# A change to a kernel

A Trainium2 kernel in raw Bass. Each change is traced through the code before it is run; then its result is given, and at the end why.

## The inputs

From the reference program:

~~~python
kernel_name = 'mk_vit_tower_postln_d1_tok_img768_r4_d5e3ba'
~~~

The reference program's inputs, by name, type and shape:

~~~text
x: float32 [64, 3, 96, 96]
L0_tok_W: float32 [192, 768]
L0_tok_b: float32 [192]
L0_attn_w_qkv: float32 [192, 576]
L0_attn_w_proj: float32 [192, 192]
L0_attn_b_proj: float32 [192]
L0_attn_temperature: float32 [12, 1, 1]
L0_ffn_input_ids: int32 [1, 512]
L0_ffn_gate_w: float32 [192, 8]
L0_ffn_gate_bias: float32 [8]
L0_ffn_w1: float32 [8, 192, 768]
L0_ffn_w2: float32 [8, 768, 192]
L0_ffn_w3: float32 [8, 192, 768]
L0_ffn_w1s: float32 [192, 768]
L0_ffn_w2s: float32 [768, 192]
L0_ffn_w3s: float32 [192, 768]
~~~

## The kernel

This version passes the check below. Parts that the changes do not touch are left out, as marked.

~~~python
from contextlib import ExitStack
import numpy as np
import concourse.bass as bass
from concourse import mybir
ALU = mybir.AluOpType
ACT = mybir.ActivationFunctionType
AX = mybir.AxisListType
F32 = mybir.dt.float32
F16 = mybir.dt.float16
I32 = mybir.dt.int32
IMAGES, CHAN, SIDE, PATCH = 64, 3, 96, 16
GRID = SIDE // PATCH
N = GRID * GRID
TOKENS = IMAGES * N
D_IN = CHAN * PATCH * PATCH
C = 192
# ... lines 17 to 19 left out
HH = 3
TRIPLES = HEADS // HH
RT = 64 + HH * HD
ROWS = HH * N
G = 8
GT = G * N
GROUPS = IMAGES // G
TM = 96
GTILES = GT // TM
E, I = 8, 768
IC = I // 128
XT = 128
SHT = TOKENS // XT
RTILES = (2 * TOKENS + E * (XT - 1)) // XT
ALLT = SHT + RTILES
SH1 = 12
# ... lines 36 to 40 left out
C1 = 128
C2 = C - C1
UPW = 2 * I
DNW = IC * C
STW = 2 * UPW + DNW
TAIL, MAIN, DOWN = 0, UPW, 2 * UPW
MAIN_LO, DOWN_LO = STW, STW + UPW
WF = STW + UPW + DNW
XS = 1024.0
HS = 256.0
WS = 2.0 ** 14
SILU_S, CLIP_HI, CLIP_LO, H_S, Y_S = range(5)
# ... lines 53 to 60 stand in the diff
        out[name] = (at, at + width)
        at += width
    return out, at
PAR, PAR_W = _columns([
    ("wtok", KI * C), ("wq", 2 * 2 * RT), ("wk", 2 * 2 * RT), ("wv", 2 * C), ("wproj", 2 * C),
    ("btok", 2), ("bproj", 2), ("wgate", 2 * E), ("temp", TRIPLES), ("gbias", E)])
TOK_W = PAR["wtok"][1]
WARM = 16
# ... lines 69 to 75 stand in the diff
    def sem(name):
        return ctx.enter_context(nc.semaphore(name))
    with ctx:
        W16 = sb("W16", [128, (E + 1) * WF], F16)
        stage = sb("stage", [128, STW])
        mains = stage[:, MAIN:STW], W16[:, E * WF:(E + 1) * WF].bitcast(F32)[:, 0:UPW + DNW]
        par = sb("par", [128, PAR_W])
# ... lines 83 to 87 left out
        shc = sb("shc", [128, NSC])
# ... lines 89 to 96 left out
        ones16 = sb("ones16", [128, XT], F16)
        before16 = sb("before16", [128, XT], F16)
# ... lines 99 to 105 stand in the diff
        fmv = sb("fmv", [128, SHT, 2])
        fve = sb("fve", [128, SHT])
        frs = sb("frs", [128, SHT])
        A_SIZES = [("xin", (128, KI, GT)), ("hT", (HC, 2, G, 64)), ("qblk", (RT, 2, G, ROWS)), ("kT", (RT, 2, 2, GT)),
                   ("vv", (128, 4, C)), ("h0b", (HC, 2, GT)), ("S0", (ROWS, 16, 64)), ("S1", (ROWS, 16, 64)),
                   ("PT0", (128, 2, TRIPLES * ROWS)), ("PT1", (128, 2, TRIPLES * ROWS)), ("oT", (RT, 2, GT)),
                   ("tmask", (ROWS, 2, 2, N)), ("h1T", (HC, GTILES, 2, TM)), ("smax", (ROWS, 2, 16)),
                   ("ssum", (ROWS, 2, 16)), ("h1g", (TM, GTILES, C)), ("stats", (TM, GTILES, 6)),
# ... lines 114 to 120 stand in the diff
            names = [f"d{i}" for i in range(len(shape))]
            return v.rearrange(f"p ({' '.join(names)}) -> p {' '.join(names)}", **dict(zip(names, shape)))
        a_at, at = {}, 0
        A = {}
        zero = arena[:, arena_w:arena_w + HW]
        for name, shape in A_SIZES:
# ... lines 127 to 130 left out
        xin, hT, qblk, kT, h0b, vv, oT, tmask, h1T = (A[n] for n in ("xin", "hT", "qblk", "kT", "h0b", "vv", "oT",
                                                                     "tmask", "h1T"))
        S, PT = [A["S0"], A["S1"]], [A["PT0"], A["PT1"]]
        smax, ssum, h1g, stats, mv, veps, rstd, ntemp = (A[n] for n in ("smax", "ssum", "h1g", "stats", "mv", "veps",
                                                                        "rstd", "ntemp"))
        def over(name, offset, shape, dt=F32):
# ... lines 137 to 154 stand in the diff
        def routing(at, *shape):
            return view(par[:, at:at + int(np.prod(shape))], shape)
# ... lines 157 to 163 stand in the diff
        logits_last = bank[5][0:TM, 400:400 + GTILES * E]
        wtotal_last = bank[6][:, 256:257]
# ... lines 166 to 168 left out
        def K(name):
            a, b = CON[name]
            return con[:, a:b]
# ... lines 172 to 175 left out
        wproj = P("wproj").rearrange("p (t n) -> p t n", t=2)
        wgate = P("wgate").rearrange("p (c n) -> p c n", c=2)
        ident = K("ident")
# ... lines 179 to 185 left out
        s_tok = sem("tok_done")
        s_hT = sem("hT_ready")
        s_h0b = sem("h0b_ready")
# ... lines 189 to 207 left out
        s_h1 = sem("h1_ready")
        s_h1o = sem("h1_out")
# ... lines 210 to 236 left out
        s_cntr = sem("counts_read")
        s_pos = sem("positions_ready")
        s_h1in = [sem(f"h1_in{q}") for q in range(3)]
        s_wgt = sem("choice_weights")
# ... lines 241 to 254 stand in the diff
        s_y = sem("y_read")
        s_yo = [sem(f"y_out{i}") for i in range(2)]
        s_shc = sem("shared_scales")
        s_wy = sem("slot_scales")
# ... lines 259 to 271 left out
        def wait_apart(eng, signal, count):
            count = count if isinstance(count, int) else eng.compute_val(count)
            eng.wait_ge(s_par, 32)
            eng.wait_ge(signal, count)
# ... lines 276 to 282 stand in the diff
                lo += 1
# ... lines 284 to 291 left out
        BATCHES = [(0, 6), (6, 12), (12, 18)]
        LATE = SHT - 2
        NORMS = [(0, 6), (6, 12), (12, LATE), (LATE, SHT)]
# ... lines 295 to 301 stand in the diff
        @block.sync
        def _(sp):
            def load_group(g):
                sp.dma_start(xin, xT[:, :, bass.ds(g * GT, GT)].rearrange("c p n -> p c n")).then_inc(s_xin, 16)
            def load_main(e, odd):
                sp.dma_start(mains[odd], w_all[bass.ds(e, 1), :, MAIN:STW]
                             .rearrange("o p n -> p (o n)")).then_inc(s_wmain[odd], 16)
            def load_tail(e):
                sp.dma_start(stage[:, TAIL:MAIN], w_all[bass.ds(e, 1), :, TAIL:MAIN]
                             .rearrange("o p n -> p (o n)")).then_inc(s_wtail, 16)
            def zero_rows(tile, tiles):
                sp.dma_start(dbuf[bass.ds(tile * XT, tiles * XT), :].rearrange("(t p) n -> p t n", p=128),
                             zero.rearrange("p (o n) -> p o n", o=1).to_broadcast([128, tiles, HW])
                             ).then_inc(s_zfill, 16)
            def store_group(g):
# ... lines 317 to 322 stand in the diff
                             rout[:, :, :, :].rearrange("p t w e -> p t (w e)")).then_inc(s_rco, 16)
            sp.dma_start(par[:, 0:TOK_W], params[:, 0:TOK_W]).then_inc(s_wtok, 16)
            load_group(0)
            sp.dma_start(par[:, TOK_W:PAR_W], params[:, TOK_W:PAR_W]).then_inc(s_par, 16)
            sp.dma_start(con[:, :], consts).then_inc(s_par, 16)
# ... lines 328 to 334 left out
            def group(g, odd, load=True, choice=True, store=True, main=True):
                if load:
                    sp.wait_ge(s_tok, g * 2 + 4)
                    load_group(g + 2)
                wait_apart(sp, s_wlo, g * 2 + 1)
                load_tail(g + 1)
                if main:
                    wait_apart(sp, s_wlo, g * 2 + 2)
                    load_main(g + 2, odd)
# ... lines 344 to 349 stand in the diff
            with sp.Fori(0, 2) as it:
                group(it * 2 + 1, 1)
# ... lines 352 to 419 stand in the diff
                    sp.wait_ge(s_fn, q + 1)
                else:
                    sp.wait_ge(s_fnl, 1)
                sp.dma_start(out[lo * XT:hi * XT, :].rearrange("(k p) n -> p k n", p=XT),
                             acc[:, lo:hi, :]).then_inc(s_fo, 16)
            sp.wait_ge(s_fo, 16 * len(NORMS))
        @block.tensor
        def _(pe):
# ... lines 428 to 544 left out
            def weights_sum(e, o):
# ... lines 546 to 548 left out
                                  skip_group_check=True)
# ... lines 550 to 556 stand in the diff
                for d in range(1, SHT + 1):
                    n = (SHT - d) * E if d > 1 else SE - E
                    if d > 1:
                        n += E
# ... lines 561 to 577 stand in the diff
                            pe.wait_ge(s_sg if k == 0 else s_up, i * 2 + n - 1)
                        col = k * I + n * (I // 2)
                        parts = ((0, 0, MAIN), (0, 0, MAIN_LO), (1, 0, MAIN), (0, 1, TAIL), (1, 1, TAIL))
                        for z, (lo, tail, at) in enumerate(parts):
                            m = pe.matmul(bank[2 * k + n][:, 0:I // 2], xT16[:, b, lo, tail, :],
                                          W16[:, bass.ds(off + at + col, I // 2)],
                                          start=(z == 0), stop=(z == len(parts) - 1))
# ... lines 585 to 591 stand in the diff
                    weights_sum(E, wtotal_last)
                for ic in range(IC):
# ... lines 594 to 597 left out
            def shared(i):
# ... lines 599 to 608 stand in the diff
                if not (isinstance(i, int) and i < 2):
                    D(i - 2, b, prev(i - 2), summing)
# ... lines 611 to 623 left out
            def group(g, start=False, last=False):
                scores(g, 0, None if last else embed(g + 1, 0))
                if not start:
                    router_T(g - 1)
                scores(g, 1, None if last else embed(g + 1, 1), routing=not start)
                probsT(g, 0)
                if not last:
                    project(g + 1, 0)
                heads(g, 0)
                if not last:
                    project(g + 1, 1)
                probsT(g, 1)
                if not last:
                    values(g + 1, (0,))
                heads(g, 1)
                if not last:
# ... lines 640 to 655 stand in the diff
                step(i, i % 2, shared, shared, counting=(i == COUNT_AT), summing=(i == COUNT_AT + 1))
# ... lines 657 to 661 left out
            tiles_from(pe, SH1 + 2, SH2, lambda i, b: step(i, b, expert_of, expert_of))
# ... lines 663 to 669 stand in the diff
        def _(act):
            AC = nc.scalar
            def hT_out(g, parts=(0, 1)):
                if not first(g) and 0 in parts:
                    act.wait_ge(s_h0b, g)
                for mt in parts:
                    act.wait_ge(s_tok, g * 2 + mt + 1)
                    AC.activation(hT[:, mt, :, 0:N], bank[mt][0:HC, 0:GT].rearrange("p (b n) -> p b n", b=G),
                                  ACT.Identity, bias=P("btok")[0:HC, mt:mt + 1]).then_inc(s_hT, 1)
            def q_out(g):
                for tp in range(2):
                    act.wait_ge(s_qk, g * 4 + 1 + tp)
                    for hh in range(HH):
                        m = AC.activation(qblk[:, tp].rearrange("p b (h n) -> p h b n", h=HH)[:, hh],
                                          bank[tp][0:RT, 0:GT].rearrange("p (b n) -> p b n", b=G), ACT.Copy,
                                          scale=K("qmask")[0:RT, hh:hh + 1])
# ... lines 686 to 736 left out
            def group(g, odd, start=False, last=False):
                if not start:
                    h1T_out(g - 1)
                if not last:
                    hT_out(g + 1, (0,))
                exps(g, 0)
                weights_hi(g, odd, (0,))
                if not last:
                    hT_out(g + 1, (1,))
                if not start:
                    logits_out(g - 1)
                weights_hi(g, odd, (1,))
                exps(g, 1)
                probsT_out(g, 0)
                if not last:
                    q_out(g + 1)
                if not start:
                    softplus_ln(g - 1)
                probsT_out(g, 1)
                if not last:
                    k_out(g + 1)
                    v_out(g + 1)
                    weights_squares(g + 1, 1 - odd)
            def scale(i, c):
# ... lines 761 to 770 stand in the diff
                        act.wait_ge(s_h, i * 2 + n - 1)
# ... lines 772 to 783 stand in the diff
                    act.wait_ge(s_yo[b], (i - (SH1 + b)) * 8)
                act.wait_ge(s_wy, i - (SH1 - 1))
                wait_apart(act, s_yd, i + 1)
                AC.activation(yy[:, b, :], bank[6][:, 0:C], ACT.Copy,
                              scale=slot_ys[:, bass.ds(i - SH1, 1)]).then_inc(s_y, 1)
            def final_norm(q):
                lo, hi = NORMS[q]
                act.wait_ge(s_fnm, q + 1)
                for k in range(lo, hi):
# ... lines 793 to 803 stand in the diff
            q_out(0)
# ... lines 805 to 809 left out
            with act.Fori(0, 2) as it:
                group(it * 2 + 2, 0)
# ... lines 812 to 824 stand in the diff
# ... lines 825 to 837 left out
            for i in (SH2, SH2 + 1):
# ... lines 839 to 845 stand in the diff
        def _(dve):
# ... lines 847 to 888 left out
            def norm(g, between):
                for t in range(GTILES):
                    dve.wait_ge(s_pj, g * GTILES + min(2 * (t // 2) + 2, GTILES))
                    V.bn_stats(stats[:, t, :], bank[6 + t // 2][0:TM, (t % 2) * C:(t % 2 + 1) * C]).then_inc(s_st, 1)
                    between()
                for t in range(GTILES):
                    wait_apart(dve, s_st, g * GTILES + t + 1)
                    V.bn_aggr(mv[:, t, :], stats[:, t, :]).then_inc(s_ag, 1)
                    between()
                dve.wait_ge(s_ag, g * GTILES + GTILES)
                V.tensor_scalar(veps, mv[:, :, 1], EPS, None, ALU.add).then_inc(s_var, 1)
                between(3)
                dve.wait_ge(s_rstd, g + 1)
                if not first(g):
                    dve.wait_ge(s_h1o, g * 16)
                    dve.wait_ge(s_hTd, g * 2)
# ... lines 905 to 910 stand in the diff
                    dve.wait_ge(s_rg, g * ROUTE_G + n[0])
                def step(ins):
                    n[0] += 1
                    ins.then_inc(s_rg, 1)
# ... lines 915 to 986 left out
            def weights_lo_main(e, odd):
                dve.wait_ge(s_whi, e * 2 + 1)
                V.scalar_tensor_tensor(out=W16[:, bass.ds(e * WF + STW, UPW + DNW)], in0=mains[odd],
                                       scalar=wscale[:, 0:1], in1=W16[:, bass.ds(e * WF + MAIN, UPW + DNW)],
                                       op0=ALU.mult, op1=ALU.subtract).then_inc(s_wlo, 1)
# ... lines 992 to 996 left out
            def scale_columns(cols, r, q, done):
# ... lines 998 to 1001 left out
                V.tensor_scalar(cols(Y_S), r, 1.0 / (HS * WS), None, ALU.mult).then_inc(done, 1)
            def group(g, odd, start=False, last=False):
                steps = iter(()) if start else choice(g - 1)
                def between(count=1):
                    for _ in range(count):
# ... lines 1007 to 1012 stand in the diff
                normalise(g, 1)
                heads_out(g, 0)
# ... lines 1015 to 1036 stand in the diff
                    if not first(i):
                        dve.wait_ge(s_hlo, i * 2 + n - 1)
                    dve.wait_ge(s_ud, i * 4 + 2 * n + 2)
                    V.tensor_scalar(up[:, part], bank[2 + n][:, 0:I // 2], hi, lo, ALU.min, ALU.max).then_inc(s_up, 1)
                    dve.wait_ge(s_up, i * 2 + n + 1)
                    dve.wait_ge(s_sg, i * 2 + n + 1)
                    V.scalar_tensor_tensor(out=up[:, part], in0=sg[:, part], scalar=SILU_LIMIT, in1=up[:, part],
                                           op0=ALU.min, op1=ALU.mult).then_inc(s_h, 1)
            def y_add(i, t):
                dve.wait_ge(s_yd, i + 1)
                V.scalar_tensor_tensor(out=acc[:, bass.ds(t, 1), :].rearrange("p o n -> p (o n)"), in0=bank[6][:, 0:C],
# ... lines 1048 to 1063 stand in the diff
            dve.wait_ge(s_ntemp, 1)
            for tp in range(2):
                for j in range(2):
                    t = 2 * tp + j
                    V.tensor_scalar(tmask[:, j, tp, :], K("eye")[0:ROWS], ntemp[:, t:t + 1], 1.0,
                                    ALU.mult, ALU.add).then_inc(s_ntemp, 1)
# ... lines 1070 to 1136 left out
            def weights_of_choices():
# ... lines 1138 to 1140 left out
                link(V.tensor_tensor(posf[0], wgt[:, 0, :], wgt[:, 1, :], ALU.add))
# ... lines 1142 to 1165 stand in the diff
                    weights_of_choices()
# ... lines 1167 to 1170 left out
                y_add(i - 2, i - 2)
# ... lines 1172 to 1177 stand in the diff
            dve.wait_ge(s_pos, 2)
# ... lines 1179 to 1182 left out
            def finish(q):
                lo, hi = NORMS[q]
                rows = acc[:, lo:hi, :]
# ... lines 1186 to 1198 left out
            def mean_rstd(q):
                lo, hi = NORMS[q]
                dve.wait_ge(s_fr, q + 1)
                V.scalar_tensor_tensor(out=fnm[:, lo:hi], in0=fmv[:, lo:hi, 0], scalar=-1.0, in1=frs[:, lo:hi],
                                       op0=ALU.mult, op1=ALU.mult).then_inc(s_fnm, 1)
            def last_norm():
                lo, hi = NORMS[-1]
                dve.wait_ge(s_fr, len(NORMS))
                for k in range(lo, hi):
                    m = V.tensor_scalar(acc[:, k, :], acc[:, k, :], fmv[:, k, 0:1], frs[:, k:k + 1],
# ... lines 1209 to 1215 stand in the diff
            dve.wait_ge(s_hy, 1)
# ... lines 1217 to 1226 left out
        def _(pool):
            PO = nc.gpsimd
# ... lines 1229 to 1248 left out
            def normalise(g, h):
                pool.wait_ge(s_sr, g * 2 + h + 1)
                s = S[h][:, :, 0:N]
                PO.tensor_tensor(s, s, ssum[:, h, :].rearrange("p (s o) -> p s o", o=1).to_broadcast([ROWS, 16, N]),
                                 ALU.mult).then_inc(s_pn[h], 1)
            def scores_sqrt(g):
                pool.wait_ge(s_rg, g * ROUTE_G + ROUTE_GS)
                if not first(g):
# ... lines 1257 to 1262 stand in the diff
                    scores_sqrt(g - 1)
                pool.wait_ge(s_var, g + 1)
# ... lines 1265 to 1270 stand in the diff
            with pool.Fori(2, GROUPS - 1) as g:
# ... lines 1272 to 1274 left out
            pool.wait_ge(s_rc, GROUPS)
# ... lines 1276 to 1278 left out
            pool.wait_ge(s_rco, 16 * (GROUPS - 1))
            pool.wait_ge(s_pj, GROUPS * GTILES)
# ... lines 1281 to 1287 stand in the diff
            def dispatch(r):
# ... lines 1289 to 1300 stand in the diff
            second_choice(0)
# ... lines 1302 to 1304 left out
            def store_slots(t):
                if t > 0:
                    pool.wait_ge(s_yo[(t - 1) % 2], 16 * ((t - 1) // 2 + 1))
                pool.wait_ge(s_y, SH1 + t + 1)
                PO.indirect_dma_start(ybuf[:, :], bass.IndirectOffsetOnAxis(ap=slot[:, t, 0:1].bitcast(I32), axis=0),
# ... lines 1310 to 1316 stand in the diff
                    store_slots(t - 1)
            store_slots(RTILES - 1)
            def add_chosen(lo, hi, signal):
                PO.tensor_tensor(fin[:, lo:hi, 0, :], fin[:, lo:hi, 0, :], fin[:, lo:hi, 1, :],
                                 ALU.add).then_inc(signal, 1)
# ... lines 1322 to 1325 left out
            for b in range(2):
                pool.wait_ge(s_yo[b], 16 * ((RTILES + 1 - b) // 2))
# ... lines 1328 to 1331 left out
                             ).then_inc(s_f[q], 16)
# ... lines 1333 to 1339 stand in the diff
                    pool.wait_ge(s_f[q], 16)
# ... lines 1341 to 1357 left out
def kernel(x, L0_tok_W, L0_tok_b, L0_attn_w_qkv, L0_attn_w_proj, L0_attn_b_proj, L0_attn_temperature,
# ... lines 1359 to 1366 left out
    params = _pack(PAR, PAR_W, 128, {
        "wtok": _chunks(f(L0_tok_W).T, 128),
        "wq": _chunks(_triples(qkv[:, 0:C]), HC),
        "wk": _chunks(_triples(qkv[:, C:2 * C]), HC),
        "wv": _chunks(qkv[:, 2 * C:], HC),
        "wproj": np.moveaxis(_triples(f(L0_attn_w_proj).T), 0, 2).transpose(1, 0, 2),
# ... lines 1373 to 1382 left out
    consts = _pack(CON, CON_W, 128, {
        "ident": np.eye(128, dtype=np.float32),
        "before": np.triu(np.ones((XT, XT), np.float32), 1),
        "eye": np.tile(np.eye(N, dtype=np.float32), (HH, 1)),
        "qmask": own * np.float32(SCALE),
        "omask": own,
# ... lines 1389 to 1407 left out
    aps = {n: nc.dram_tensor(n, a.shape, F32, kind="ExternalInput").ap() for n, a in arrays.items()}
# ... lines 1409 to 1417 stand in the diff
~~~

## The check

Each version is built for the chip and then run in the instruction-level simulator with its race detector on. The run must end, and the outputs must be finite and agree with the reference within bounds. A version can fail by a data race, a semaphore race, a deadlock, NaN or inf, wrong values, a read of memory that it has not written, or a refusal by the build. The simulator fills memory that was never written with NaN and refuses most reads of bytes that still belong to an earlier tile.

## Change 1, to the kernel above

~~~diff
--- before.py
+++ after.py
@@ -53,8 +53,10 @@
 NSC = 5
 ROUTE_G = 20
 ROUTE_GS = 9
-HW = C + 2
-ROW_ID, ROW_W = C, C + 1
+HX = 4 * C1
+DX = HX + 16
+HW = DX // 2
+ROW_ID, ROW_W = HX // 2, HX // 2 + 1
 def _columns(fields):
     at, out = 0, {}
     for name, width in fields:
@@ -69,7 +71,7 @@
 CON, CON_W = _columns([
     ("ident", 128), ("before", XT), ("eye", N), ("qmask", HH), ("omask", HH), ("rank8", E),
     ("rowid", SHT), ("padid", 1), ("steps", SHT), ("tileno", RTILES), ("upto", E * E), ("below", E * E)])
-def build_program(nc, xT, params, consts, w_all, out, xbuf, dbuf, ybuf, rbuf):
+def build_program(nc, xT, params, consts, w_all, out, xbuf, xb16, dbuf, ybuf, rbuf):
     ctx = ExitStack()
     def sb(name, shape, dt=F32):
         return ctx.enter_context(nc.sbuf_tensor(name, shape, dt))
@@ -99,7 +101,7 @@
         both = sb("both", [128, SHT * E], F16)
         pos = sb("pos", [XT, 2, SHT], I32)
         wgt = sb("wgt", [XT, 2, SHT])
-        slot = sb("slot", [XT, RTILES, 2])
+        slot_raw = sb("slot", [XT, RTILES * 2])
         slot_ys = sb("slot_ys", [XT, RTILES])
         fnm = sb("fnm", [128, SHT])
         fstats = sb("fstats", [128, SHT, 6])
@@ -114,7 +116,9 @@
                    ("mv", (TM, GTILES, 2)), ("veps", (TM, GTILES)), ("rstd", (TM, GTILES)), ("ntemp", (ROWS, TRIPLES))]
         arena_w = sum(int(np.prod(s[1:])) for _, s in A_SIZES)
         B_FROM = sum(int(np.prod(dict(A_SIZES)[n][1:])) for n in ("xin", "hT", "qblk", "kT"))
-        arena = sb("arena", [128, max(arena_w + HW, B_FROM + SHT * (HW + C))])
+        F_SIZES = [("xT16", 4 * XT), ("hhT1", I), ("sg", I), ("hhT0", I), ("up", I), ("hsp0", I), ("yy", 2 * C)]
+        H_FROM = sum(n for _, n in F_SIZES)
+        arena = sb("arena", [128, max(arena_w + HW, H_FROM + SHT * (HW + C))])
         def view(v, shape):
             if len(shape) == 1:
                 return v
@@ -137,18 +141,27 @@
             n = int(np.prod(shape)) * (2 if dt == F16 else 4) // 4
             v = arena[:, a_at[name] + offset:a_at[name] + offset + n]
             return view(v.bitcast(F16) if dt == F16 else v, shape)
-        xt = over("xin", 0, (2, 2 * C1))
-        xT16 = over("xin", 4 * C1, (2, 2, 2, XT), F16)
-        sg = over("hT", 64, (I,))
-        up = over("qblk", 0, (I,))
-        hsp = over("qblk", I, (2, 2, I // 2), F16)
-        yy = over("kT", 0, (2, C))
-        hhT = [over("kT", 2 * C, (2, 2, IC // 2, XT), F16), over("xin", 8 * C1, (2, 2, IC // 2, XT), F16)]
-        h1 = over("vv", 0, (SHT, HW))
-        h1_id = over("vv", 0, (SHT * HW,)).bitcast(I32).rearrange("p (k n) -> p k n", n=HW)[:, :, ROW_ID]
-        acc = over("vv", SHT * HW, (SHT, C))
-        assert a_at["vv"] == B_FROM and 2 * C + IC * XT <= a_at["vv"] - a_at["kT"]
-        assert 8 * C1 + IC * XT <= a_at["hT"] + 64 and 64 + I <= a_at["qblk"] - a_at["hT"]
+        f_at = dict(zip([n for n, _ in F_SIZES], np.cumsum([0] + [n for _, n in F_SIZES]).tolist()))
+        def front(name, shape, dt=F32):
+            at = f_at[name]
+            v = arena[:, at:at + dict(F_SIZES)[name]]
+            return view(v.bitcast(F16) if dt == F16 else v, shape)
+        PSP = 1536
+        xT16 = front("xT16", (2, 2, 2, XT), F16)
+        sg, up = front("sg", (I,)), front("up", (I,))
+        hsp = [front("hsp0", (2, 2, I // 2), F16), view(par[:, PSP:PSP + I].bitcast(F16), (2, 2, I // 2))]
+        assert PSP + I <= PAR["wproj"][0]
+        yy = front("yy", (2, C))
+        hhT = [front(f"hhT{b}", (2, 2, IC // 2, XT), F16) for b in range(2)]
+        h16_raw = arena[:, H_FROM:H_FROM + SHT * HW]
+        h16 = view(h16_raw.bitcast(F16), (SHT, DX))
+        h16_id = view(h16_raw.bitcast(I32), (SHT, HW))[:, :, ROW_ID]
+        h16_w = view(h16_raw, (SHT, HW))[:, :, ROW_W]
+        h16_pad = view(h16_raw, (SHT, HW))[:, :, ROW_W + 1:HW]
+        h1 = acc = view(arena[:, H_FROM + SHT * HW:H_FROM + SHT * (HW + C)], (SHT, C))
+        assert H_FROM <= B_FROM
+        h16g = view(W16[0:TM, E * WF + 2 * (UPW + DNW):(E + 1) * WF], (GTILES, HX))
+        slot = view(slot_raw[:, :], (RTILES, 2))
         assert 2 * WF == SHT * 2 * C * 2
         fin = view(W16[:, WF:3 * WF].bitcast(F32), (SHT, 2, C))
         SE = SHT * E
@@ -157,7 +170,7 @@
         R3 = routing(0, SHT, 3, E)
         own_at = 3 * SE
         small_at = 9 * SE
-        assert small_at + 3 * RTILES + 2 * SHT + 5 * E <= PAR["btok"][0] and RTILES * E <= 3 * SE
+        assert small_at + 3 * RTILES + 2 * SHT + 5 * E <= PSP and RTILES * E <= 3 * SE
         bank = [ctx.enter_context(nc.psum_tensor(f"bank{i}", [128, 512], F32)) for i in range(8)]
         wtotal = bank[5][:, 500:501]
         logits = bank[4][0:TM, 440:440 + GTILES * E]
@@ -241,14 +254,16 @@
         s_mark = sem("second_choice_marked")
         s_scat = [sem(f"rows_dispatched{r}") for r in range(4)]
         s_xl = [sem(f"x_in{i}") for i in range(2)]
-        s_xd = sem("x_transposed")
-        s_xh = sem("x_hi")
-        s_xT = sem("x_lo")
         s_ud = sem("up_done")
         s_sg = sem("silu_ready")
         s_up = sem("up_clipped")
         s_h = sem("h_ready")
-        s_hT16 = [sem(f"h_transposed{q}") for q in range(2)]
+        s_hT16 = [[sem(f"h_transposed{b}{q}") for q in range(2)] for b in range(2)]
+        s_h16h = sem("rows_hi")
+        s_h16 = sem("rows_split")
+        s_x16o = sem("split_rows_out")
+        s_x16in = [sem(f"split_rows_in{q}") for q in range(3)]
+        s_sl = [sem(f"slots_in{b}") for b in range(2)]
         s_hhi = sem("h_hi")
         s_hlo = sem("h_lo")
         s_yd = sem("y_done")
@@ -276,7 +291,7 @@
         def first(i):
             return isinstance(i, int) and i == 0
         def x_landed(i, b):
-            return (i - b) * 24 + 48
+            return (i - b) * 8 + 16
         def tiles_from(eng, lo, hi, body):
             if lo % 2:
                 body(lo, 1)
@@ -295,7 +310,7 @@
         RUNS = [(0, 0, 9), (0, 9, SHT), (1, 0, 9), (1, 9, SHT)]
         EMBED_AFTER = (1, 2, 4, 5, 6, 7)
         ROUTER_AFTER = (4, 5, 7)
-        COUNT_AT = 3
+        COUNT_AT = 4
         WEIGHTS_AT = COUNT_AT + 2
         STRAIGHT = SH1
         block = ctx.enter_context(nc.Block())
@@ -317,6 +332,10 @@
                 sp.wait_ge(s_h1, g * GTILES + GTILES)
                 sp.dma_start(xbuf[bass.ds(g * GT, GT), :].rearrange("(t p) n -> p t n", p=TM),
                              h1g).then_inc(s_h1o, 16)
+            def store_split(g):
+                sp.wait_ge(s_h16, g + 1)
+                sp.dma_start(xb16[bass.ds(g * GT, GT), :].rearrange("(t p) n -> p t n", p=TM),
+                             h16g).then_inc(s_x16o, 16)
             def store_choice(g):
                 sp.wait_ge(s_rc, g + 1)
                 sp.dma_start(rbuf[bass.ds(g * GT, GT), :].rearrange("(t p) n -> p t n", p=TM),
@@ -344,6 +363,8 @@
                 if choice:
                     zero_rows((g - 1) * ZPART, ZPART)
                     store_choice(g - 1)
+                if choice:
+                    store_split(g - 1)
                 if store:
                     store_group(g)
             group(0, 0, choice=False)
@@ -352,68 +373,76 @@
                 group(it * 2 + 2, 0)
             group(5, 1)
             group(GROUPS - 2, 0, load=False)
-            def load_x(row, b):
-                for at, a, n in ((0, 0, C1), (C1, C1, C2), (C, C1, C2)):
-                    sp.dma_start(xt[:, b, at:at + n], xbuf[bass.ds(row, XT), a:a + n]).then_inc(s_xl[b], 16)
-            def load_slots(t, b):
-                sp.dma_start(xt[:, b, 0:C], dbuf[bass.ds(t * XT, XT), 0:C]).then_inc(s_xl[b], 16)
-                sp.dma_start(xt[:, b, C:2 * C1], dbuf[bass.ds(t * XT, XT), C1:C]).then_inc(s_xl[b], 16)
-                sp.dma_start(slot[:, bass.ds(t, 1), :], dbuf[bass.ds(t * XT, XT), C:HW]
-                             .rearrange("p (o n) -> p o n", o=1)).then_inc(s_xl[b], 16)
-            sp.wait_ge(s_tok, 2 * GROUPS)
-            sp.wait_ge(s_h1o, 16 * (GROUPS - 1))
-            load_x(0, 0)
-            load_x(XT, 1)
-            group(GROUPS - 1, 1, load=False, store=False, choice=False, main=False)
-            def load_h1(q):
-                lo, hi = BATCHES[q]
-                sp.dma_start(h1[:, lo:hi, 0:C], xbuf[lo * XT:hi * XT, :].rearrange("(k p) n -> p k n", p=XT)
-                             ).then_inc(s_h1in[q], 16)
-            sp.wait_ge(s_xd, 1)
-            load_x(2 * XT, 0)
-            store_group(GROUPS - 1)
-            store_choice(GROUPS - 2)
-            sp.wait_ge(s_xd, 2)
-            load_x(3 * XT, 1)
+            def turn_x(n, b, rows):
+                if not (isinstance(n, int) and n < 2):
+                    wait_apart(sp, s_ud, n * 4 - 4)
+                sp.dma_start_transpose(xT16[:, b].rearrange("p z c n -> p (z c) n"), rows).then_inc(s_xl[b], 16)
+            def shared_rows(n):
+                return xb16[bass.ds(n * XT, XT), :]
             def turn_h(i, b):
                 for q in range(2):
                     if q == 0 and not (isinstance(i, int) and i < 2):
                         wait_apart(sp, s_yd, i - 1)
                     wait_apart(sp, s_hlo, i * 2 + q + 1)
                     sp.dma_start_transpose(hhT[b][:, q].rearrange("p z c n -> p (z c) n"),
-                                           hsp[:, q].rearrange("p z n -> p (z n)")).then_inc(s_hT16[q], 16)
+                                           hsp[b][:, q].rearrange("p z n -> p (z n)")).then_inc(s_hT16[b][q], 16)
+            def load_h1(q):
+                lo, hi = BATCHES[q]
+                sp.dma_start(h1[:, lo:hi, :], xbuf[lo * XT:hi * XT, :].rearrange("(k p) n -> p k n", p=XT)
+                             ).then_inc(s_h1in[q], 16)
+            def load_split(q):
+                lo, hi = BATCHES[q]
+                sp.dma_start(h16[:, lo:hi, 0:HX], xb16[lo * XT:hi * XT, :].rearrange("(k p) n -> p k n", p=XT)
+                             ).then_inc(s_x16in[q], 16)
+            sp.wait_ge(s_tok, 2 * GROUPS)
+            store_split(GROUPS - 2)
+            sp.wait_ge(s_x16o, 16 * (GROUPS - 1))
+            turn_x(0, 0, shared_rows(0))
+            turn_x(1, 1, shared_rows(1))
+            group(GROUPS - 1, 1, load=False, store=False, choice=False, main=False)
+            store_group(GROUPS - 1)
+            store_choice(GROUPS - 2)
             sp.wait_ge(s_h1o, 16 * GROUPS)
             sp.wait_ge(s_lgr, GROUPS)
             sp.wait_ge(s_pj, GROUPS * GTILES)
+            load_split(0)
+            load_split(1)
+            turn_x(2, 0, shared_rows(2))
+            turn_h(0, 0)
+            store_split(GROUPS - 1)
             load_h1(0)
-            turn_h(0, 0)
-            sp.wait_ge(s_xd, 3)
-            load_x(4 * XT, 0)
+            turn_x(3, 1, shared_rows(3))
+            turn_h(1, 1)
+            sp.wait_ge(s_x16o, 16 * GROUPS)
+            load_split(2)
+            turn_x(4, 0, shared_rows(4))
+            turn_h(2, 0)
             load_h1(1)
-            turn_h(1, 1)
-            sp.wait_ge(s_xd, 4)
-            load_x(5 * XT, 1)
+            turn_x(5, 1, shared_rows(5))
+            turn_h(3, 1)
             load_h1(2)
-            turn_h(2, 0)
             def next_x(skipped):
                 def body(n, b):
-                    sp.wait_ge(s_xd, n - 1)
-                    load_x((n - skipped) * XT, b)
-                    turn_h(n - 3, 1 - b)
+                    turn_x(n, b, shared_rows(n - skipped))
+                    turn_h(n - 2, b)
                 return body
+            def load_slots(t, b):
+                turn_x(t + SH1, b, dbuf[bass.ds(t * XT, XT), 0:HX // 2].bitcast(F16))
+                if not (isinstance(t, int) and t < 2):
+                    wait_apart(sp, s_wy, t - 1)
+                sp.dma_start(slot[:, bass.ds(t, 1), :], dbuf[bass.ds(t * XT, XT), ROW_ID:ROW_W + 1]
+                             .rearrange("p (o n) -> p o n", o=1)).then_inc(s_sl[b], 16)
             def next_slots(n, b):
-                sp.wait_ge(s_xd, n - 1)
                 load_slots(n - SH1, b)
-                turn_h(n - 3, 1 - b)
+                turn_h(n - 2, b)
             tiles_from(sp, 6, SH1, next_x(0))
-            turn_h(SH1 - 3, (SH1 - 3) % 2)
+            turn_h(SH1 - 2, SH1 % 2)
             for (c, lo, hi), done in zip(RUNS, s_scat):
                 sp.wait_ge(done, 16 * (hi - lo))
-            sp.wait_ge(s_xd, SH1 - 1)
             load_slots(0, SH1 % 2)
             tiles_from(sp, SH1 + 1, SH2, next_slots)
             tiles_from(sp, SH2, ALLT, next_x(RTILES))
-            for i in range(ALLT - 3, ALLT):
+            for i in range(ALLT - 2, ALLT):
                 turn_h(i, i % 2)
             for q, (lo, hi) in enumerate(NORMS):
                 if hi < SHT:
@@ -550,7 +579,6 @@
                 m.then_inc(s_wM, 1)
             def counts(i):
                 pe.wait_ge(s_both, 1)
-                pe.wait_ge(s_xT, i + 2)
                 o = bank[7][:, 2 * XT:2 * XT + SE + E]
                 pe.matmul(o[:, 0:SE], before16[:, :], both[:, :], start=True, stop=False, skip_group_check=True)
                 pe.matmul(o[:, SE:], ones16[:, :], both[:, SE - E:], start=False, stop=False, skip_group_check=True)
@@ -561,17 +589,8 @@
                     m = pe.matmul(o[:, d * E:d * E + n], ones16[:, :], both[:, 0:n], start=False, stop=(d == SHT),
                                   skip_group_check=True)
                 m.then_inc(s_cnt, 1)
-            def X(i, b):
-                pe.wait_ge(s_xl[b], x_landed(i, b))
-                if not first(i):
-                    pe.wait_ge(s_xT, i)
-                if isinstance(i, int) and i == COUNT_AT + 2:
-                    pe.wait_ge(s_cntr, 1)
-                for c in range(2):
-                    m = pe.transpose(bank[7][:, c * XT:(c + 1) * XT], xt[:, b, c * C1:(c + 1) * C1], ident)
-                m.then_inc(s_xd, 1)
             def U(i, b, off):
-                pe.wait_ge(s_xT, i + 1)
+                wait_apart(pe, s_xl[b], x_landed(i, b))
                 for n in range(2):
                     for k in range(2):
                         if not first(i):
@@ -585,7 +604,7 @@
                         m.then_inc(s_ud, 1)
             def D(i, b, off, summing=False):
                 for q in range(2):
-                    pe.wait_ge(s_hT16[q], i * 16 + 16)
+                    pe.wait_ge(s_hT16[b][q], (i - b) * 8 + 16)
                 if not first(i):
                     pe.wait_ge(s_y, i)
                 if summing:
@@ -599,10 +618,8 @@
                 return 0
             def expert_of(i):
                 return pe.value_load(tile_w[0:1, bass.ds(i - SH1, 1)], min_val=0, max_val=E * WF)
-            def step(i, b, prev, cur, more=True, counting=False, summing=False):
+            def step(i, b, prev, cur, counting=False, summing=False):
                 cur = cur(i)
-                if more:
-                    X(i + 1, 1 - b)
                 U(i, b, cur)
                 if counting:
                     counts(i)
@@ -640,16 +657,13 @@
                     values(g + 1, (1,))
                     pe.wait_ge(s_k, g * 4 + 8)
                 else:
-                    X(0, 0)
-                    pe.wait_ge(s_xT, 1)
+                    U(0, 0, 0)
                 proj(g)
             group(0, start=True)
             with pe.Fori(1, GROUPS - 1) as g:
                 group(g)
             group(GROUPS - 1, last=True)
-            U(0, 0, 0)
             router_T(GROUPS - 1, 4)
-            X(1, 1)
             for t in range(GTILES):
                 router_tile(GROUPS - 1, t, logits_last, None)
             for i in range(1, COUNT_AT + 2):
@@ -663,7 +677,7 @@
             for i in (SH2, SH2 + 1):
                 step(i, i % 2, expert_of, shared)
             tiles_from(pe, SH2 + 2, ALLT - 1, lambda i, b: step(i, b, shared, shared))
-            step(ALLT - 1, (ALLT - 1) % 2, shared, shared, more=False)
+            step(ALLT - 1, (ALLT - 1) % 2, shared, shared)
             for i in (ALLT - 2, ALLT - 1):
                 D(i, i % 2, 0)
         @block.scalar
@@ -761,10 +775,6 @@
                 if isinstance(i, int) and (i < SH1 or i >= SH2):
                     return shc[:, c:c + 1]
                 return sct[:, c, bass.ds(i - SH1, 1)]
-            def x_hi(i, b):
-                act.wait_ge(s_xd, i + 1)
-                AC.activation(xT16[:, b, 0, :, :], bank[7][:, 0:2 * XT].rearrange("p (c n) -> p c n", c=2),
-                              ACT.Copy, scale=XS).then_inc(s_xh, 1)
             def silu(i, col):
                 for n in range(2):
                     if not first(i):
@@ -772,12 +782,12 @@
                     wait_apart(act, s_ud, i * 4 + 2 * n + 1)
                     AC.activation(sg[:, n * (I // 2):(n + 1) * (I // 2)], bank[n][:, 0:I // 2], ACT.Silu,
                                   scale=col).then_inc(s_sg, 1)
-            def h_hi(i, col):
+            def h_hi(i, b, col):
                 for q in range(2):
-                    if not first(i):
-                        act.wait_ge(s_hT16[q], i * 16)
+                    if not (isinstance(i, int) and i < 2):
+                        act.wait_ge(s_hT16[b][q], (i - b) * 8)
                     wait_apart(act, s_h, i * 2 + q + 1)
-                    AC.activation(hsp[:, q, 0, :], up[:, q * (I // 2):(q + 1) * (I // 2)], ACT.Copy,
+                    AC.activation(hsp[b][:, q, 0, :], up[:, q * (I // 2):(q + 1) * (I // 2)], ACT.Copy,
                                   scale=col).then_inc(s_hhi, 1)
             def y_out(i, b, reused=True):
                 if reused:
@@ -793,11 +803,9 @@
                     m = AC.activation(acc[:, k, :], acc[:, k, :], ACT.Identity, scale=frs[:, k:k + 1],
                                       bias=fnm[:, k:k + 1])
                 m.then_inc(s_fn, 1)
-            def step(i, b, cur, more=True):
-                if more:
-                    x_hi(i + 1, 1 - b)
+            def step(i, b, cur):
                 silu(i, scale(i, SILU_S) if cur else shc[:, SILU_S:SILU_S + 1])
-                h_hi(i, scale(i, H_S) if cur else shc[:, H_S:H_S + 1])
+                h_hi(i, b, scale(i, H_S) if cur else shc[:, H_S:H_S + 1])
             act.wait_ge(s_par, 32)
             act.wait_ge(s_zero, 1)
             hT_out(0)
@@ -812,13 +820,12 @@
                 group(it * 2 + 3, 1)
             group(6, 0)
             group(GROUPS - 1, 1, last=True)
-            x_hi(0, 0)
             act.wait_ge(s_shc, 1)
+            act.wait_ge(s_h0b, GROUPS)
             silu(0, shc[:, SILU_S:SILU_S + 1])
             h1T_out(GROUPS - 1, 4)
-            x_hi(1, 1)
             logits_out(GROUPS - 1, logits_last)
-            h_hi(0, shc[:, H_S:H_S + 1])
+            h_hi(0, 0, shc[:, H_S:H_S + 1])
             softplus_ln(GROUPS - 1)
             for i in range(1, WEIGHTS_AT):
                 if i == COUNT_AT:
@@ -839,7 +846,7 @@
                 step(i, i % 2, False)
                 y_out(i - 2, i % 2)
             tiles_from(act, SH2 + 2, ALLT - 1, lambda i, b: step(i, b, False))
-            step(ALLT - 1, (ALLT - 1) % 2, False, more=False)
+            step(ALLT - 1, (ALLT - 1) % 2, False)
             for q in range(len(NORMS) - 1):
                 final_norm(q)
         @block.vector
@@ -905,6 +912,12 @@
                 for t in range(GTILES):
                     V.tensor_scalar(h1g[:, t, :], bank[6 + t // 2][0:TM, (t % 2) * C:(t % 2 + 1) * C],
                                     mv[:, t, 0:1], rstd[:, t:t + 1], ALU.subtract, ALU.mult).then_inc(s_h1, 1)
+            def split_lo(g):
+                wait_apart(dve, s_h16h, g + 1)
+                for at, a in ((2 * C1, 0), (2 * C1 + C, C1)):
+                    m = V.scalar_tensor_tensor(out=h16g[:, :, at:at + C - a], in0=h1g[:, :, a:C], scalar=XS,
+                                               in1=h16g[:, :, a:C], op0=ALU.mult, op1=ALU.subtract)
+                m.then_inc(s_h16, 1)
             def choice(g):
                 n = [0]
                 def before():
@@ -1007,6 +1020,8 @@
                         next(steps, None)
                 mask_max(g, 0)
                 weights_scale(g, wtotal)
+                if not start:
+                    split_lo(g - 1)
                 sums(g, 0)
                 mask_max(g, 1)
                 sums(g, 1)
@@ -1015,22 +1030,19 @@
                 weights_lo_tail(g)
                 between(9)
                 heads_out(g, 1)
-                weights_lo_main(g, odd)
+                if not last:
+                    weights_lo_main(g, odd)
+                norm(g, between)
                 if last:
-                    x_lo(0, 0)
-                norm(g, between)
+                    split_lo(g)
                 between(ROUTE_G)
             def scale(i, c):
                 return sct[:, c, bass.ds(i - SH1, 1)]
-            def x_lo(i, b):
-                dve.wait_ge(s_xh, i + 1)
-                V.scalar_tensor_tensor(out=xT16[:, b, 1, :, :], in0=bank[7][:, 0:2 * XT].rearrange("p (c n) -> p c n", c=2),
-                                       scalar=XS, in1=xT16[:, b, 0, :, :], op0=ALU.mult, op1=ALU.subtract).then_inc(s_xT, 1)
-            def h_lo(i, col):
+            def h_lo(i, b, col):
                 for q in range(2):
                     dve.wait_ge(s_hhi, i * 2 + q + 1)
-                    V.scalar_tensor_tensor(out=hsp[:, q, 1, :], in0=up[:, q * (I // 2):(q + 1) * (I // 2)], scalar=col,
-                                           in1=hsp[:, q, 0, :], op0=ALU.mult, op1=ALU.subtract).then_inc(s_hlo, 1)
+                    V.scalar_tensor_tensor(out=hsp[b][:, q, 1, :], in0=up[:, q * (I // 2):(q + 1) * (I // 2)], scalar=col,
+                                           in1=hsp[b][:, q, 0, :], op0=ALU.mult, op1=ALU.subtract).then_inc(s_hlo, 1)
             def up_h(i, hi, lo):
                 for n in range(2):
                     part = slice(n * (I // 2), (n + 1) * (I // 2))
@@ -1048,16 +1060,14 @@
                                        scalar=shc[:, Y_S:Y_S + 1],
                                        in1=h1[:, bass.ds(t, 1), 0:C].rearrange("p o n -> p (o n)"),
                                        op0=ALU.mult, op1=ALU.add).then_inc(s_y, 1)
-            def step(i, b, cur, more=True, aside=None):
-                if more:
-                    x_lo(i + 1, 1 - b)
+            def step(i, b, cur, aside=None):
                 if aside:
                     aside()
                 if cur:
                     up_h(i, scale(i, CLIP_HI), scale(i, CLIP_LO))
                 else:
                     up_h(i, shc[:, CLIP_HI:CLIP_HI + 1], shc[:, CLIP_LO:CLIP_LO + 1])
-                h_lo(i, scale(i, H_S) if cur else shc[:, H_S:H_S + 1])
+                h_lo(i, b, scale(i, H_S) if cur else shc[:, H_S:H_S + 1])
             dve.wait_ge(s_par, 32)
             V.tensor_copy(before16[:, :], K("before"))
             V.tensor_scalar(ntemp, P("temp")[0:ROWS], -1.0, None, ALU.mult).then_inc(s_ntemp, 1)
@@ -1142,24 +1152,28 @@
                 link(V.tensor_scalar(posf[0], posf[0], 1e-6, None, ALU.max))
                 link(V.reciprocal(posf[0], posf[0]))
                 for q in range(3):
-                    dve.wait_ge(s_h1in[q], 16)
-                V.tensor_copy(h1_id, K("rowid"))
-                V.tensor_tensor(h1[:, :, ROW_W], wgt[:, 0, :], posf[0], ALU.mult)
+                    dve.wait_ge(s_x16in[q], 16)
+                V.memset(h16_pad, 0.0)
+                V.tensor_copy(h16_id, K("rowid"))
+                V.tensor_tensor(h16_w, wgt[:, 0, :], posf[0], ALU.mult)
                 V.tensor_tensor(wgt[:, 1, :], wgt[:, 1, :], posf[0], ALU.mult).then_inc(s_wgt, 1)
             CLIPS = shc[:, CLIP_HI:CLIP_HI + 1], shc[:, CLIP_LO:CLIP_LO + 1]
             up_h(0, *CLIPS)
-            x_lo(1, 1)
+            h_lo(0, 0, shc[:, H_S:H_S + 1])
+            weights_lo_main(GROUPS - 1, 1)
             steps = choice(GROUPS - 1)
             def choose(count):
                 for _ in range(count):
                     next(steps, None)
-            h_lo(0, shc[:, H_S:H_S + 1])
-            step(1, 1, False, aside=lambda: choose(ROUTE_GS))
+            choose(ROUTE_GS)
+            step(1, 1, False)
             step(2, 0, False, aside=lambda: choose(ROUTE_G))
-            for q in range(3):
-                dve.wait_ge(s_h1in[q], 16)
+            dve.wait_ge(s_h1in[0], 16)
             y_add(0, 0)
             for i in range(3, STRAIGHT):
+                if i == 7:
+                    for q in (1, 2):
+                        dve.wait_ge(s_h1in[q], 16)
                 step(i, i % 2, False)
                 if i == COUNT_AT:
                     both_choices()
@@ -1172,6 +1186,7 @@
                 if i == COUNT_AT + 2:
                     weights_lo_tail(E)
                 elif i == COUNT_AT + 3:
+                    dve.wait_ge(s_x16o, 16 * GROUPS)
                     weights_lo_main(E, 0)
                 elif i == COUNT_AT + 4:
                     tile_tables()
@@ -1209,7 +1224,7 @@
                                         ALU.subtract, ALU.mult)
                 m.then_inc(s_fnl, 1)
             for i in range(SH2, ALLT):
-                step(i, i % 2, False, more=(i < ALLT - 1))
+                step(i, i % 2, False)
                 if i > SH2 + 1:
                     y_add(i - 2, i - 2 - RTILES)
             finish(0)
@@ -1257,6 +1272,12 @@
                     wait_apart(pool, s_rco, g * 16)
                 PO.tensor_tensor(rout[:, :, 2, :], rl[:, 6, :].rearrange("p (t e) -> p t e", t=GTILES),
                                  phalf[:, :].rearrange("p (t e) -> p t e", t=GTILES), ALU.pow).then_inc(s_rs, 1)
+            def split_rows(g):
+                wait_apart(pool, s_h1, g * GTILES + GTILES)
+                if not first(g):
+                    wait_apart(pool, s_x16o, g * 16)
+                PO.tensor_scalar(h16g[:, :, 0:C], h1g, XS, None, ALU.mult)
+                PO.tensor_scalar(h16g[:, :, C:2 * C1], h1g[:, :, C1:C], XS, None, ALU.mult).then_inc(s_h16h, 1)
             def group(g, start=False, last=False):
                 normalise(g, 0)
                 if not start:
@@ -1265,6 +1286,7 @@
                 PO.tensor_tensor(rstd, veps, mhalf[0:TM, 0:GTILES], ALU.pow).then_inc(s_rstd, 1)
                 if not last:
                     h0b_out(g + 1)
+                split_rows(g)
             h0b_out(0)
             group(0, start=True)
             group(1)
@@ -1281,7 +1303,7 @@
             PO.dma_start(R3.rearrange("p k w e -> p k (w e)"),
                          rbuf.rearrange("(k p) n -> p k n", p=XT)).then_inc(s_rin, 16)
             for q in range(3):
-                pool.wait_ge(s_h1in[q], 16)
+                pool.wait_ge(s_x16in[q], 16)
             pool.wait_ge(s_zfill, 16 * (GROUPS - 1))
             pool.wait_ge(s_wgt, 1)
             pool.wait_ge(s_pos, 1)
@@ -1289,12 +1311,12 @@
                 c, lo, hi = RUNS[r]
                 for k in range(lo, hi):
                     PO.indirect_dma_start(dbuf[:, :], bass.IndirectOffsetOnAxis(ap=pos[:, c, k:k + 1], axis=0),
-                                          h1[:, k, :], None).then_inc(s_scat[r], 16)
+                                          h16_raw[:, k * HW:(k + 1) * HW], None).then_inc(s_scat[r], 16)
             def second_choice(r):
                 c, lo, hi = RUNS[r]
                 pool.wait_ge(s_scat[r], 16 * (hi - lo))
-                PO.tensor_scalar(h1_id[:, lo:hi], K("rowid")[:, lo:hi], 1.0, None, ALU.add).then_inc(s_mark, 1)
-                PO.tensor_copy(h1[:, lo:hi, ROW_W], wgt[:, 1, lo:hi]).then_inc(s_mark, 1)
+                PO.tensor_scalar(h16_id[:, lo:hi], K("rowid")[:, lo:hi], 1.0, None, ALU.add).then_inc(s_mark, 1)
+                PO.tensor_copy(h16_w[:, lo:hi], wgt[:, 1, lo:hi]).then_inc(s_mark, 1)
                 pool.wait_ge(s_mark, 2 * r + 2)
             dispatch(0)
             dispatch(1)
@@ -1310,7 +1332,7 @@
                                       yy[:, t % 2, :], None).then_inc(s_yo[t % 2], 16)
             pool.wait_ge(s_pos, 2)
             for t in range(RTILES):
-                pool.wait_ge(s_xl[t % 2], x_landed(SH1 + t, t % 2))
+                pool.wait_ge(s_sl[(SH1 + t) % 2], 16 * (t // 2 + 1))
                 PO.tensor_tensor(slot_ys[:, t:t + 1], slot[:, t, 1:2], sct[:, Y_S, t:t + 1],
                                  ALU.mult).then_inc(s_wy, 1)
                 if t > 0:
@@ -1333,7 +1355,7 @@
             pool.wait_ge(s_f[2], 16)
             add_chosen(LATE, SHT, s_y01l)
             pool.wait_ge(s_y01l, 1)
-            PO.tensor_tensor(h1[:, LATE:SHT, 0:C], h1[:, LATE:SHT, 0:C], fin[:, LATE:SHT, 0, :],
+            PO.tensor_tensor(h1[:, LATE:SHT, :], h1[:, LATE:SHT, :], fin[:, LATE:SHT, 0, :],
                              ALU.add).then_inc(s_hy, 1)
             for q in range(3):
                 if q < 2:
@@ -1409,9 +1431,10 @@
     out = nc.dram_tensor("out", (TOKENS, C), F32, kind="ExternalOutput").ap()
     rows = RTILES * XT
     xbuf = nc.dram_tensor("xbuf", (TOKENS, C), F32, kind="Internal").ap()
+    xb16 = nc.dram_tensor("xb16", (TOKENS, HX), F16, kind="Internal").ap()
     dbuf = nc.dram_tensor("dbuf", (rows, HW), F32, kind="Internal").ap()
     ybuf = nc.dram_tensor("ybuf", (2 * TOKENS + XT, C), F32, kind="Internal").ap()
     rbuf = nc.dram_tensor("rbuf", (TOKENS, 3 * E), F32, kind="Internal").ap()
-    build_program(nc, **aps, out=out, xbuf=xbuf, dbuf=dbuf, ybuf=ybuf, rbuf=rbuf)
+    build_program(nc, **aps, out=out, xbuf=xbuf, xb16=xb16, dbuf=dbuf, ybuf=ybuf, rbuf=rbuf)
     r = run_bass_kernel_spmd(nc, [arrays], core_ids=[0])
     return r.results[0]["out"].reshape(IMAGES, N, C)
~~~

### Trace

1. Hunks in order.
- Constants: HX=512, DX=528, HW=264, ROW_ID=256, ROW_W=257.
- New DRAM tensor `xb16`; `slot` becomes a view.
- Arena resized; `F_SIZES`, `H_FROM`, `front`, `h16*`, `h1 = acc`, `h16g` inside W16 slot E, `hsp[1]` inside `par`.
- Semaphores: `s_xd`, `s_xh`, `s_xT` go; `s_h16h`, `s_h16`, `s_x16o`, `s_x16in`, `s_sl` and per-buffer `s_hT16` arrive. `x_landed` and `COUNT_AT` change.
- Sync: `store_split`, `turn_x`, `load_split`, new order of loads.
- PE: `X` removed, U(0) moves before `proj(7)`. ACT: `x_hi` removed. DVE: `split_lo`, later `weights_lo_main(7)`. Pool: `split_rows`, dispatch from `h16_raw`. Host: `xb16`.

2. Split layout. Pool writes h16g columns 0:192 and 192:256; DVE writes 256:448 (a=0) and 448:512 (a=128). All 512 columns are written, giving hi main, hi tail twice, lo main, lo tail twice. That is the chunk order `xT16[:, b, lo, tail, :]` expects after transposition. SBUF operands only, so `tensor_scalar` on Pool and `scalar_tensor_tensor` on DVE are legal.

3. Does h16g fit? UPW=1536, DNW=1152, WF=6912. Its start is 2*(2688)=5376 in slot E and its width is 1536 = 3*512. `mains[1]` ends at 5376, so there is no overlap. `weights_lo_main(E, 0)` writes 4224:6912 and overlaps it, but now follows `dve.wait_ge(s_x16o, 16 * GROUPS)`. ACT's write of slot E against the later read of `mains[1]` lies in left-out lines; those are not guessed.

4. Split handshake. Pool g=0 has no reuse wait; g=3 waits s_x16o 48, after stores 0..2; g=7 waits 112. Sync stores splits 0..5 in groups 1..6, then `store_split(GROUPS - 2)`, seven in all, so the 112 wait is met. `split_lo(6)` runs early in DVE group 7. h1g is overwritten by norm(g) only after `split_lo(g-1)`, which waited for Pool. No cycle appears: split_rows(7) needs the store of 6, which needs split_lo(6), before norm(7).

5. Transposed loads. For n=0,1 there is no reuse wait; n=2 waits s_ud 4, n=6 waits 20, n=ALLT-1 waits for U(n-2). PE waits 16, 16, 32, 32. One increment of each `s_xl[b]` is in flight. All transposes issue from SP, so two transposing streams never exist. A 16-bit source, 128 partitions and 512 columns are regular. The dbuf view bitcasts 256 fp32 columns into 512 fp16.

6. Rows of xb16. turn_x(0..3) reads rows up to 511, and load_split(1) up to 1535; the first seven groups cover 2016. load_split(2) follows the wait at 128.

7. h buffers. turn_h(i) waits s_yd i-1, so D(i-2) has read hhT[b]. h_hi(2) waits `s_hT16[0][q]` 16, D(2) waits 32. hsp[1] occupies par 1536:2304, below wproj at 2432. Its first write follows s_h of step 1, after the last projections. Routing ends by 1296+129+36+40=1501, the bound in the assert.

8. PE order. U(0) writes banks 0 to 3 before proj(7); heads_out banks are left out. `x_lo(0,0)` formerly forced heads_out(7,1) first through s_xT. In the printed code, embed and q use banks 0 and 1 for the next group while attention runs, which suggests they are free here, though the head banks cannot be confirmed. counts at i=4 waits s_both, after DVE has read bank 7 in norm.

9. Slots and y. load_slots(t) waits s_wy t-1, so Pool has consumed t-2 and one s_sl increment is in flight. Counts 16*(t//2+1) match. `s_h1in[0]` covers tiles 0..5; `if i == 7` waits for the rest before y_add of tile 6. acc in place of h1 is an elementwise in-place operation. `h16_pad` is filled before s_wgt, so dispatch reads 264 written words.

10. Arena map in words: xin 0, hT 1728, qblk 2752, kT 4480, vv 5632. With 4 triples of 108 rows: h0b 6400, S0 6976, S1 8000, PT0 9024, PT1 9888, oT 10752, tmask 11328, h1T 11472, smax 12048, ssum 12080, h1g 12112, stats 12688, end arena_w=12722. `zero` is 12722:12986. H_FROM=512+5*768+384=4736; h16 runs 4736:9488; h1 runs 9488:12944. Growth is 70 words a partition; the SBUF total cannot be formed.

11. Front part: sg 1280:2048 enters hT, and ACT adds `act.wait_ge(s_h0b, GROUPS)` before silu(0). up and hsp0 lie in qblk, whose last reads precede U(0) on PE. load_split and load_h1 follow s_h1o, s_lgr and s_pj. h1g is also read by split_lo(7); load_h1(2) writes 11792:12944 after s_x16o 128, which implies s_h16. That closes.

12. What of `zero`? Tile 16 of h1 is 12560:12752 and tile 17 is 12752:12944, so load_h1(2) writes `zero` at 12722:12944. Before the change h1 and acc ended at 5632+18*386=12580, below 12722, so this overlap is new. Readers of `zero` are the DMAs of `zero_rows`, the last printed one in group 6, counted by s_zfill. Which wait holds load_h1(2) back? Sync waits, among others, on s_tok, s_x16o, s_h1o, s_lgr, s_pj, s_ud, s_hlo and s_yd; none of its waits is on s_zfill. The only printed wait on it is Pool's `pool.wait_ge(s_zfill, 16 * (GROUPS - 1))`, before dispatch, and sync looks at s_scat only after load_h1(2).

13. Can the queue close it? Both are on SP. The Trainium skill's page "DMA: Bandwidth & Descriptors" says completion is not FIFO per issuing engine, and names the completion semaphore as the author's ordering. It does say that, within one engine's queue, a later completion implies earlier reads finished, which makes damage in time unlikely; nothing orders across engines. No semaphore path orders this write after the reads.

14. Weighing. Counts, layouts and waits of the new pipeline close where printed. The open place is load_h1(2) over `zero`, unordered against zero_rows reads, so a data race is the forecast. Time separation makes wrong zeros improbable, and a detector that gives one queue an order would let it pass. The banks of step 8 and hidden weight lines are smaller risks.

Verdict before the run: it fails with a data race (chance of passing: 42 in 100).

### Result

The version passed the check. It also gave the right result on a Trainium2 chip.

## Why change 1 passed

A near version produced NaN or inf:

~~~text
NonfiniteError: arena has 5 nan elements, 0.007398200757575758%
~~~

From that version to this one:

~~~diff
--- before.py
+++ after.py
@@ -163,5 +163,4 @@
         h16g = view(W16[0:TM, E * WF + 2 * (UPW + DNW):(E + 1) * WF], (GTILES, HX))
         slot = view(slot_raw[:, :], (RTILES, 2))
-        slot16 = view(slot_raw[:, :].bitcast(F16), (RTILES, 4))
         assert 2 * WF == SHT * 2 * C * 2
         fin = view(W16[:, WF:3 * WF].bitcast(F32), (SHT, 2, C))
@@ -328,5 +327,5 @@
             def zero_rows(tile, tiles):
                 sp.dma_start(dbuf[bass.ds(tile * XT, tiles * XT), :].rearrange("(t p) n -> p t n", p=128),
-                             zero.bitcast(F16).rearrange("p (o n) -> p o n", o=1).to_broadcast([128, tiles, DX])
+                             zero.rearrange("p (o n) -> p o n", o=1).to_broadcast([128, tiles, HW])
                              ).then_inc(s_zfill, 16)
             def store_group(g):
@@ -429,6 +428,8 @@
                 return body
             def load_slots(t, b):
-                turn_x(t + SH1, b, dbuf[bass.ds(t * XT, XT), 0:HX])
-                sp.dma_start(slot16[:, bass.ds(t, 1), :], dbuf[bass.ds(t * XT, XT), HX:HX + 4]
+                turn_x(t + SH1, b, dbuf[bass.ds(t * XT, XT), 0:HX // 2].bitcast(F16))
+                if not (isinstance(t, int) and t < 2):
+                    wait_apart(sp, s_wy, t - 1)
+                sp.dma_start(slot[:, bass.ds(t, 1), :], dbuf[bass.ds(t * XT, XT), ROW_ID:ROW_W + 1]
                              .rearrange("p (o n) -> p o n", o=1)).then_inc(s_sl[b], 16)
             def next_slots(n, b):
@@ -1311,5 +1312,5 @@
                 for k in range(lo, hi):
                     PO.indirect_dma_start(dbuf[:, :], bass.IndirectOffsetOnAxis(ap=pos[:, c, k:k + 1], axis=0),
-                                          h16[:, k, :], None).then_inc(s_scat[r], 16)
+                                          h16_raw[:, k * HW:(k + 1) * HW], None).then_inc(s_scat[r], 16)
             def second_choice(r):
                 c, lo, hi = RUNS[r]
@@ -1432,5 +1433,5 @@
     xbuf = nc.dram_tensor("xbuf", (TOKENS, C), F32, kind="Internal").ap()
     xb16 = nc.dram_tensor("xb16", (TOKENS, HX), F16, kind="Internal").ap()
-    dbuf = nc.dram_tensor("dbuf", (rows, DX), F16, kind="Internal").ap()
+    dbuf = nc.dram_tensor("dbuf", (rows, HW), F32, kind="Internal").ap()
     ybuf = nc.dram_tensor("ybuf", (2 * TOKENS + XT, C), F32, kind="Internal").ap()
     rbuf = nc.dram_tensor("rbuf", (TOKENS, 3 * E), F32, kind="Internal").ap()
~~~

The delicate place is the dispatched row. It holds 512 fp16 values, then an int32 row id and an fp32 weight, and one DMA moves both kinds.

The near version moved `h16[:, k, :]` into an F16 `dbuf`. That operand has 128 × 528 = 67584 elements, and 5/67584 is exactly the message's 0.0073982%. So the five NaNs sit in one arena row tile read as fp16. Ids stay small, so neither of their halves has an all-ones fp16 exponent. The low half of a weight's mantissa has one in about 1 case in 32, or 4 of 128 rows. The memory was written and its bits were right; only the type was wrong.

Here `h16_raw[:, k * HW:(k + 1) * HW]` and the F32 `dbuf` carry whole words. A weight is then a finite fp32 and an id a tiny one. A pair of finite fp16 values cannot form an fp32 NaN, because its high half would itself need an all-ones fp16 exponent.

On the way back only `0:HX // 2` is viewed as F16, while `ROW_ID:ROW_W + 1` stays F32. `V.memset(h16_pad, 0.0)` fills the other six words.

The deciding rule, that operands are tested for finiteness at their access dtype, is read off the message's percentage, which fits the operand's fp16 element count; the message names no dtype.

The trace in hindsight. The forecast was wrong. Steps 12 and 13 found a real overlap: `load_h1(2)` writes 12722:12944, inside `zero`. Step 13 then claimed "No semaphore path orders this write after the reads", which is false.

In `group`, `zero_rows` is issued before `store_split(g - 1)` on the same queue. That store has 96 partitions, so it runs on all 16 engines, and sync waits `sp.wait_ge(s_x16o, 16 * (GROUPS - 1))`. The DMA page says that when a later descriptor completes, an earlier one in that engine's queue has finished reading. The full count therefore covers each engine, and the reads of `zero` are over. The step cited this rule but did not apply it engine by engine. That the detector credits the same order is likely, not shown.

Step 5 noted the bitcast of the `dbuf` view, but step 9 passed over the type of the dispatched row. It counted 264 written words without asking how id and weight bits read under each dtype. `h16_id` and `h16_w` beside the F16 view `h16` showed the mix.

To carry over. When integer or fp32 fields are packed beside fp16 data, check the dtype under which every DMA carries the row, since this simulator tests finiteness in that dtype. When a DMA may overwrite another's source, check whether a later store on the same queue, using every engine, has been waited for in full.
